# A change to a kernel

A Trainium2 kernel in Tile for eight cores. Each change is traced through the code before it is run; then its result is given, and at the end why.

## The inputs

From the reference program:

~~~python
kernel_name = 'mk_prb_d1_jaxref_r8_b5fa3d'
~~~

The reference program's inputs, by name, type and shape, before any split over the cores:

~~~text
L0_attn_x: bfloat16 [16, 256, 256]
L0_attn_gamma: bfloat16 [256]
L0_attn_beta: bfloat16 [256]
L0_attn_W1: bfloat16 [128, 256]
L0_attn_b1: bfloat16 [128]
L0_attn_W2: bfloat16 [64, 128]
L0_attn_b2: bfloat16 [64]
L0_attn_W3: bfloat16 [1, 64]
L0_attn_b3: bfloat16 [1]
L0_attn_Wqkv: bfloat16 [192, 256]
L0_attn_bqkv: bfloat16 [192]
L0_attn_Wout: bfloat16 [256, 64]
L0_attn_bout: bfloat16 [256]
L0_ffn_router: bfloat16 [256, 8]
L0_ffn_w_up_gate: bfloat16 [8, 256, 352]
L0_ffn_w_down: bfloat16 [8, 176, 256]
L0_ffn_shared_w_up_gate: bfloat16 [256, 1408]
L0_ffn_shared_w_down: bfloat16 [704, 256]
~~~

## The kernel

This version passes the check below.

~~~python
import concourse.bass as bass
from concourse import mybir
F32 = mybir.dt.float32
F16 = mybir.dt.float16
BF = mybir.dt.bfloat16
U16 = mybir.dt.uint16
ALU = mybir.AluOpType
AF = mybir.ActivationFunctionType
AX = mybir.AxisListType
EPS = 1e-5
CAP = 1280
NEG = -3.0e38
def input_shard_spec():
    return {"L0_attn_x": (("core_a", "core_b", "hbm"), None, None)}
def kernel(tc, ins, outs):
    nc = tc.nc
    V, S, G, T, Y = nc.vector, nc.scalar, nc.gpsimd, nc.tensor, nc.sync
    x = ins["L0_attn_x"]
    out = outs[0]
    groups = [list(range(8))]
    from contextlib import ExitStack
    es = ExitStack()
    C = es.enter_context(tc.sbuf_pool(name="const", bufs=1))
    W = es.enter_context(tc.sbuf_pool(name="work", bufs=2))
    PP = es.enter_context(tc.psum_pool(name="pp", bufs=2))
    PM = es.enter_context(tc.psum_pool(name="pm", bufs=3))
    PSM = es.enter_context(tc.psum_pool(name="psm", bufs=1))
    def col(name, n=128):
        return C.tile([n, 1], F32, name=name)
    xt = C.tile([128, 4, 256], BF, name="xt")
    xf = x[:, :, :].rearrange("b (h p) d -> p (b h) d", p=128)
    w1 = C.tile([128, 256], BF, name="w1")
    gb = C.tile([128, 2, 2], BF, name="gb")
    b1b = C.tile([128, 1], BF, name="b1b")
    b2b = C.tile([128, 1], BF, name="b2b")
    b3b = C.tile([128, 1], BF, name="b3b")
    w3b = C.tile([128, 1], BF, name="w3b")
    w2 = C.tile([64, 128], BF, name="w2")
    Y.dma_start(out=xt[:, 0, :], in_=xf[:, 0, :])
    S.dma_start(out=xt[:, 1, :], in_=xf[:, 1, :])
    Y.dma_start(out=w1[:], in_=ins["L0_attn_W1"][:, :])
    with nc.allow_non_contiguous_dma("tiny vectors"):
        S.dma_start(out=gb[:, 0, :], in_=ins["L0_attn_gamma"][:].rearrange("(a p) -> p a", p=128))
        Y.dma_start(out=b1b[:], in_=ins["L0_attn_b1"][:].unsqueeze(1))
        Y.dma_start(out=w2[:], in_=ins["L0_attn_W2"][:, :])
        S.dma_start(out=xt[:, 2:4, :], in_=xf[:, 2:4, :])
        for h in range(2):
            Y.dma_start(out=b2b[64 * h:64 * h + 64, :], in_=ins["L0_attn_b2"][:].unsqueeze(1))
        for h in range(2):
            Y.dma_start(out=w3b[64 * h:64 * h + 64, :], in_=ins["L0_attn_W3"][:, :].rearrange("a b -> b a"))
        Y.dma_start(out=b3b[:], in_=ins["L0_attn_b3"][:].partition_broadcast(128))
        Y.dma_start(out=gb[:, 1, :], in_=ins["L0_attn_beta"][:].rearrange("(a p) -> p a", p=128))
    rt = C.tile([128, 2, 8], BF, name="rt")
    Y.dma_start(out=rt[:], in_=ins["L0_ffn_router"][:, :].rearrange("(a p) e -> p a e", p=128))
    NF = 2112
    wg = C.tile([128, 2, NF], BF, name="wg")
    wu = C.tile([128, 2, NF], BF, name="wu")
    wd = C.tile([128, 17, 256], BF, name="wd")
    wug = ins["L0_ffn_w_up_gate"]
    sug = ins["L0_ffn_shared_w_up_gate"]
    for a in range(2):
        Y.dma_start(out=wg[:, a, 1408:NF], in_=sug[128 * a:128 * a + 128, 0:704])
        Y.dma_start(out=wu[:, a, 1408:NF], in_=sug[128 * a:128 * a + 128, 704:1408])
    wqkv = C.tile([64, 3, 256], BF, name="wqkv")
    Y.dma_start(out=wqkv[:], in_=ins["L0_attn_Wqkv"][:, :].rearrange("(t f) d -> f t d", f=64))
    bkv = C.tile([128, 3, 4], BF, name="bkv")
    with nc.allow_non_contiguous_dma("tiny vectors"):
        for g in range(8):
            Y.dma_start(
                out=bkv[16 * g:16 * g + 16, :, :],
                in_=ins["L0_attn_bqkv"][:].rearrange("(t s c) -> s t c", t=3, s=16))
    wo = C.tile([128, 2, 64], BF, name="wo")
    Y.dma_start(out=wo[:], in_=ins["L0_attn_Wout"][:, :].rearrange("(a p) k -> p a k", p=128))
    bo = C.tile([128, 256], BF, name="bo")
    Y.dma_start(out=bo[:], in_=ins["L0_attn_bout"][:].partition_broadcast(128))
    for a in range(2):
        Y.dma_start(out=wg[:, a, 0:1408].rearrange("p (e i) -> p e i", e=8),
                    in_=wug[:, 128 * a:128 * a + 128, 0:176].rearrange("e p i -> p e i"))
        Y.dma_start(out=wu[:, a, 0:1408].rearrange("p (e i) -> p e i", e=8),
                    in_=wug[:, 128 * a:128 * a + 128, 176:352].rearrange("e p i -> p e i"))
    Y.dma_start(out=wd[:, 0:11, :],
                in_=ins["L0_ffn_w_down"][:, :, :].rearrange("e i d -> (e i) d").rearrange("(t p) d -> p t d", p=128))
    Y.dma_start(out=wd[:, 11:16, :],
                in_=ins["L0_ffn_shared_w_down"][0:640, :].rearrange("(t p) d -> p t d", p=128))
    Y.dma_start(out=wd[0:64, 16, :], in_=ins["L0_ffn_shared_w_down"][640:704, :])
    PEe = mybir.EngineType.PE
    pe_order = ExitStack()
    pe_order.enter_context(tc.manual_schedule(engines={PEe}))
    act_order = ExitStack()
    act_order.enter_context(tc.manual_schedule(engines={mybir.EngineType.Activation}))
    setup = tc.manual_schedule(engines={mybir.EngineType.DVE, mybir.EngineType.Pool})
    setup.__enter__()
    ones = C.tile([128, 128], F32, name="ones")
    V.memset(ones[:], 1.0)
    wrm = C.tile([128, 512], BF, name="wrm")
    V.memset(wrm[:], 0.0)
    dum = C.tile([128, 1], F32, name="dum")
    S.activation(out=dum[:], in_=ones[:, 0:1], func=AF.Sqrt)
    idf = C.tile([128, 128], F32, name="idf")
    G.affine_select(out=idf[:], in_=ones[:], pattern=[[-1, 128]], compare_op=ALU.is_equal,
                    fill=0.0, base=0, channel_multiplier=1)
    idb = C.tile([128, 128], BF, name="idb")
    V.tensor_copy(out=idb[:], in_=idf[:])
    i2 = C.tile([128, 64], F16, name="i2")
    id16 = C.tile([128, 128], F16, name="id16")
    nid16 = C.tile([128, 128], F16, name="nid16")
    gmask = C.tile([128, 128], F16, name="gmask")
    ndiag = C.tile([128, 2, 256], F32, name="ndiag")
    one256 = W.tile([128, 256], F32, name="one256", tag="xh")
    onesb = C.tile([128, 128], BF, name="onesb")
    rtri = C.tile([128, 8, 8], F32, name="rtri")
    ltri = C.tile([128, 128], BF, name="ltri")
    wqz = C.tile([128, 2, 4, 240], F16, name="wqz")
    b3 = col("b3")
    V.tensor_copy(out=i2[0:64, :], in_=idf[0:64, 0:64])
    V.tensor_copy(out=i2[64:128, :], in_=idf[64:128, 64:128])
    V.tensor_copy(out=id16[:], in_=idf[:])
    V.tensor_scalar(out=nid16[:], in0=idf[:], scalar1=-1.0, scalar2=None, op0=ALU.mult)
    V.memset(one256[:], 1.0)
    V.memset(onesb[:], 1.0)
    gbf = C.tile([128, 2, 2], F32, name="gbf")
    for ih in range(2):
        G.affine_select(out=ndiag[:, ih, :], in_=one256[:], pattern=[[-1, 256]], compare_op=ALU.not_equal,
                        fill=0.0, base=128 * ih, channel_multiplier=1)
    gm1 = W.tile([128, 128], F32, name="gm1", tag="gm1", bufs=1)
    G.affine_select(out=gm1[:], in_=ones[:], pattern=[[-16, 8], [0, 16]], compare_op=ALU.is_ge,
                    fill=0.0, base=0, channel_multiplier=1)
    G.affine_select(out=gmask[:], in_=gm1[:], pattern=[[16, 8], [0, 16]], compare_op=ALU.is_ge,
                    fill=0.0, base=15, channel_multiplier=-1)
    G.affine_select(out=ltri[:], in_=ones[:], pattern=[[1, 128]], compare_op=ALU.is_gt,
                    fill=0.0, base=0, channel_multiplier=-1)
    G.affine_select(out=rtri[:].rearrange("p a b -> p (a b)"), in_=ones[:, 0:64], pattern=[[1, 8], [-1, 8]],
                    compare_op=ALU.is_gt, fill=0.0, base=0, channel_multiplier=0)
    G.tensor_copy(out=gbf[:, 0, :], in_=gb[:, 0, :])
    b1 = col("b1"); G.tensor_copy(out=b1[:], in_=b1b[:])
    G.memset(wqz[:], 0.0)
    b2 = col("b2"); G.tensor_copy(out=b2[:], in_=b2b[:])
    w3 = C.tile([128, 2], F16, name="w3")
    G.memset(w3[:], 0.0)
    G.tensor_copy(out=w3[0:64, 0:1], in_=w3b[0:64, :])
    pool_last = G.tensor_copy(out=w3[64:128, 1:2], in_=w3b[64:128, :])
    def warm(k):
        ps = PP.tile([128, 1024], F32, name="pwarm", tag="pp")
        for _ in range(k):
            T.matmul(out=ps[:, 0:512], lhsT=wrm[:, 0:128], rhs=wrm[:], start=True, stop=True)
    def mm(name, p=128, n=512, dt=F32):
        return PM.tile([p, n], dt, name=name, tag="mm")
    xht = C.tile([128, 2, 512], F32, name="xht")
    hneg = C.tile([128, 512], F32, name="hneg")
    hd = C.tile([128, 512, 2], F16, name="hd")
    u16 = C.tile([128, 512], F16, name="u16")
    c16 = C.tile([128, 512], F16, name="c16")
    mv = C.tile([128, 4, 2], F32, name="mv")
    rat = C.tile([128, 4], F32, name="rat")
    rp = C.tile([128, 2, 2, 2], F32, name="rp")
    sq = C.tile([128, 2, 2, 2], F32, name="sq")
    w1g = C.tile([128, 2, 128], F32, name="w1g")
    w2t = C.tile([128, 128], F16, name="w2t")
    w2n = C.tile([128, 64], F16, name="w2n")
    anchors = []
    def ln(b):
        st = W.tile([128, 2, 6], F32, name="st", tag="st")
        ve = W.tile([128, 2, 2], F32, name="ve", tag="ve")
        for v in range(2):
            u = 2 * b + v
            V.bn_stats(out=st[:, v, :], in_=xt[:, u, :])
            V.bn_aggr(out=mv[:, u, :], in_=st[:, v, :])
        m_ = mv[:, 2 * b:2 * b + 2, :]
        V.tensor_scalar(out=ve[:, :, 0:1], in0=m_[:, :, 1:2], scalar1=EPS, scalar2=None, op0=ALU.add)
        V.tensor_scalar(out=ve[:, :, 1:2], in0=m_[:, :, 1:2], scalar1=1.0 + EPS,
                        scalar2=EPS * EPS, op0=ALU.mult, op1=ALU.add)
        yield
        S.activation(out=sq[:, b], in_=ve[:], func=AF.Sqrt)
        V.reciprocal(out=rp[:, b], in_=sq[:, b])
        yield
        xh = W.tile([128, 2, 256], F32, name="xh", tag="xh")
        ps = mm(f"pxh{b}")
        for v in range(2):
            u = 2 * b + v
            V.tensor_scalar(out=xh[:, v, :], in0=xt[:, u, :], scalar1=mv[:, u, 0:1], scalar2=rp[:, b, v, 1:2],
                            op0=ALU.subtract, op1=ALU.mult)
            for a in range(2):
                T.transpose(out=ps[:, 256 * a + 128 * v:256 * a + 128 * v + 128],
                            in_=xh[:, v, 128 * a:128 * a + 128], identity=idf[:])
        yield
        bc = slice(256 * b, 256 * b + 256)
        V.tensor_copy(out=xht[:, 0, bc], in_=ps[:, 0:256])
        S.activation(out=xht[:, 1, bc], in_=ps[:, 256:512], func=AF.Copy)
        yield
        ps = mm(f"ph{b}", n=256)
        for a in range(2):
            T.matmul(out=ps[:], lhsT=w1g[:, a, :], rhs=xht[:, a, bc], start=(a == 0), stop=(a == 1))
        anchors.append(S.activation(out=u16[:, bc], in_=ps[:], func=AF.Identity, bias=b1[:], scale=1.0))
        anchors.append(V.tensor_scalar(out=hneg[:, bc], in0=ps[:], scalar1=-1.0, scalar2=None, op0=ALU.mult))
    def hid2(b):
        bc = slice(256 * b, 256 * b + 256)
        S.activation(out=hd[:, bc, :], in_=hneg[:, bc].unsqueeze(2).broadcast_to([128, 256, 2]), func=AF.Copy,
                     scale=-1.0)
        yield
        ps = mm(f"pc{b}", n=256)
        T.matmul(out=ps[:], lhsT=w2t[:], rhs=u16[:, bc], start=True, stop=True)
        S.activation(out=c16[:, bc], in_=ps[:], func=AF.Identity, bias=b2[:], scale=1.0)
    g0 = ln(0)
    next(g0)
    warm(5)
    next(g0)
    ps = mm("pw1", dt=BF, n=1024)
    for a in range(2):
        T.transpose(out=ps[:, 128 * a:128 * a + 128], in_=w1[:, 128 * a:128 * a + 128], identity=idb[:])
    for a in range(2):
        S.activation(out=w1g[:, a, :], in_=ps[:, 128 * a:128 * a + 128], func=AF.Copy, scale=gbf[:, 0, a:a + 1])
    warm(3)
    next(g0)
    warm(1)
    next(g0)
    for _ in g0:
        pass
    ps = mm("pw2", dt=BF, n=1024)
    T.transpose(out=ps[:, 0:64], in_=w2[:], identity=idb[0:64, 0:64])
    S.activation(out=w2t[:].rearrange("p (a f) -> p a f", a=2),
                 in_=ps[:, 0:64].unsqueeze(1).broadcast_to([128, 2, 64]), func=AF.Copy)
    S.activation(out=w2n[:], in_=ps[:, 0:64], func=AF.Copy, scale=-1.0)
    for _ in hid2(0):
        pass
    setup.__exit__(None, None, None)
    for a_ in (anchors[0], anchors[1], pool_last):
        es.enter_context(tc.issue_after(getattr(a_, "ins", a_)))
    def rows_ts(b, j0, pat):
        pt = W.tile([128, 8, 256], F16, name="pt", tag="pt", bufs=6)
        bc = slice(256 * b, 256 * b + 256)
        for rr, e in enumerate(pat):
            j = 256 * b + j0 + rr
            if e == "A":
                S.activation(out=pt[:, rr, :], in_=u16[:, bc], func=AF.Relu, bias=hneg[:, j:j + 1], scale=1.0)
            else:
                (G if e == "P" else V).tensor_scalar(out=pt[:, rr, :], in0=u16[:, bc], scalar1=hneg[:, j:j + 1],
                                                     scalar2=0.0, op0=ALU.add, op1=ALU.max)
        return pt
    def rows_s(c0, n, j0, nj):
        pt = W.tile([128, nj, n], F16, name="pts", tag="pts", bufs=4)
        G.tensor_tensor(out=pt[:], in0=u16[:, c0:c0 + n].unsqueeze(1).broadcast_to([128, nj, n]),
                        in1=hd[:, j0:j0 + nj, 0:1].broadcast_to([128, nj, n]), op=ALU.subtract)
        return pt
    def rows_s2(pt):
        V.tensor_scalar(out=pt[:], in0=pt[:], scalar1=0.0, scalar2=None, op0=ALU.max)
        return pt
    def rows_tt(c0, n, j0, nj):
        pt = W.tile([128, nj, n], F16, name="pt", tag="pt", bufs=6)
        V.tensor_tensor(
            out=pt[:].rearrange("p j (i c) -> p j i c", c=2),
            in0=u16[:, c0:c0 + n].rearrange("p (i c) -> p i c", c=2).unsqueeze(1).broadcast_to([128, nj, n // 2, 2]),
            in1=hd[:, j0:j0 + nj, :].unsqueeze(2).broadcast_to([128, nj, n // 2, 2]), op=ALU.min)
        return pt
    def layer2(pt, n, c0=None):
        m = 512 // n
        pp = PP.tile([128, 1024], F32, name="pp", tag="pp")
        ptv = pt[:].rearrange("p (s t) i -> p t s i", t=2)
        if c0 is not None:
            for bk in range(2):
                for t in range(2):
                    T.matmul(out=pp[64 * t:64 * t + 64, 512 * bk:512 * bk + 512], lhsT=i2[64 * bk:64 * bk + 64, :],
                             rhs=c16[64 * bk:64 * bk + 64, c0:c0 + n].unsqueeze(1).broadcast_to([64, m, n]),
                             start=True, stop=False)
        for bk in range(2):
            for t in range(2):
                T.matmul(out=pp[64 * t:64 * t + 64, 512 * bk:512 * bk + 512],
                         lhsT=w2t[:, 0:64] if c0 is None else w2n[:],
                         rhs=ptv[:, t, m * bk:m * bk + m, :], start=(c0 is None), stop=True)
        q = W.tile([128, 1024], F16, name="q", tag="q", bufs=5)
        if c0 is None:
            S.activation(out=q[:], in_=pp[:], func=AF.Relu, bias=b2[:], scale=1.0)
        else:
            S.activation(out=q[:], in_=pp[:], func=AF.Relu)
        return q
    def layer3(q, n, simp, j0, ih=0):
        for c in range(8):
            if n == 256:
                dst = simp[:, c % 2, j0 + 2 * (c // 2):j0 + 2 * (c // 2) + 2]
            else:
                dst = simp[:, ih, j0 + 2 * c:j0 + 2 * c + 2]
            T.matmul(out=dst, lhsT=q[:, 128 * c:128 * c + 128], rhs=w3[:], start=True, stop=True)
    base = C.tile([128, 4, 256], F32, name="base")
    xn0 = C.tile([128, 4, 256], BF, name="xn0")
    x0tb = C.tile([128, 2, 512], BF, name="x0tb")
    bcf = C.tile([128, 2, 4], F32, name="bcf")
    call = C.tile([128, 8, 8], F32, name="call")
    ee = C.tile([128, 4, 8], F32, name="ee")
    pos = C.tile([128, 4, 8], F32, name="pos")
    def x0():
        for u in range(4):
            V.tensor_scalar(out=xn0[:, u, :], in0=xt[:, u, :], scalar1=mv[:, u, 0:1],
                            scalar2=rp[:, u // 2, u % 2, 0:1], op0=ALU.subtract, op1=ALU.mult)
        rr = rp[:, :, :, 0:1].rearrange("p a b c -> p (a b c)")
        V.tensor_tensor(out=rat[:], in0=rr, in1=sq[:, :, :, 1:2].rearrange("p a b c -> p (a b c)"), op=ALU.mult)
        V.tensor_scalar(out=bcf[:, 0, :], in0=rr, scalar1=1.0, scalar2=None, op0=ALU.add)
        V.scalar_tensor_tensor(out=bcf[:, 1, :], in0=mv[:, :, 0], scalar=-1.0, in1=rr, op0=ALU.mult, op1=ALU.mult)
        V.tensor_copy(out=b3[:], in_=b3b[:])
        yield
        ps = mm("px0", dt=BF, n=1024)
        for a in range(2):
            for u in range(4):
                o = 512 * a + 128 * u
                T.transpose(out=ps[:, o:o + 128], in_=xn0[:, u, 128 * a:128 * a + 128], identity=idb[:])
        for a in range(2):
            S.activation(out=x0tb[:, a, :], in_=ps[:, 512 * a:512 * a + 512], func=AF.Copy)
    def base0():
        for u in range(4):
            G.tensor_scalar(out=base[:, u, :], in0=xt[:, u, :], scalar1=bcf[:, 0, u:u + 1],
                            scalar2=bcf[:, 1, u:u + 1], op0=ALU.mult, op1=ALU.add)
            yield
    cbp = C.tile([128, 11, 512], BF, name="cbp")
    cbd = nc.dram_tensor("cbd", [8, 512], BF)
    def router():
        rtf = C.tile([128, 2, 8], F32, name="rtf")
        V.tensor_copy(out=rtf[:], in_=rt[:])
        lg = C.tile([128, 4, 8], F32, name="lg")
        ps = mm("plg", p=8)
        for a in range(2):
            T.matmul(out=ps[:], lhsT=rtf[:, a, :], rhs=xht[:, a, :], start=(a == 0), stop=(a == 1))
        lgt = W.tile([8, 512], F32, name="lgt", tag="xh")
        S.activation(out=lgt[:], in_=ps[:], func=AF.Copy)
        yield
        ps = mm("plt", n=32)
        for u in range(4):
            T.transpose(out=ps[:, 8 * u:8 * u + 8], in_=lgt[:, 128 * u:128 * u + 128], identity=idf[0:8, 0:8])
        for u in range(4):
            V.tensor_scalar(out=lg[:, u, :], in0=ps[:, 8 * u:8 * u + 8], scalar1=rat[:, u:u + 1], scalar2=None,
                            op0=ALU.mult)
        top = C.tile([128, 4, 8], F32, name="top")
        rep = C.tile([128, 4, 8], F32, name="rep")
        for u in range(4):
            V.max(out=top[:, u, :], in_=lg[:, u, :])
        vfix = C.tile([128, 4, 8], F32, name="vfix")
        V.memset(vfix[:], NEG)
        V.tensor_copy(out=vfix[:, :, 0:2], in_=top[:, :, 0:2])
        for u in range(4):
            V.match_replace(out=rep[:, u, :], in_to_replace=vfix[:, u, :], in_values=lg[:, u, :], imm_value=NEG)
        sel01 = C.tile([128, 4, 8], F32, name="sel01")
        V.tensor_tensor(out=sel01[:], in0=rep[:], in1=lg[:], op=ALU.not_equal)
        selb = C.tile([128, 4, 8], BF, name="selb")
        V.tensor_copy(out=selb[:], in_=sel01[:])
        le = C.tile([128, 4, 8], F32, name="le")
        es_ = C.tile([128, 4], F32, name="es_")
        V.tensor_tensor(out=es_[:], in0=top[:, :, 0], in1=top[:, :, 1], op=ALU.add)
        V.scalar_tensor_tensor(out=le[:], in0=es_[:].unsqueeze(2).broadcast_to([128, 4, 8]), scalar=-0.5, in1=lg[:],
                               op0=ALU.mult, op1=ALU.add)
        yield
        S.activation(out=ee[:], in_=le[:], func=AF.Tanh)
        V.tensor_scalar(out=ee[:], in0=ee[:], scalar1=1.0, scalar2=0.5, op0=ALU.add, op1=ALU.mult)
        V.tensor_tensor(out=ee[:], in0=ee[:], in1=sel01[:], op=ALU.mult)
        yield
        ps = mm("ppos")
        for u in range(4):
            T.matmul(out=ps[:, 8 * u:8 * u + 8], lhsT=ltri[:], rhs=selb[:, u, :], start=True, stop=(u == 0))
            for k in range(u):
                T.matmul(out=ps[:, 8 * u:8 * u + 8], lhsT=onesb[:], rhs=selb[:, k, :], start=False, stop=(k == u - 1))
        for k in range(4):
            T.matmul(out=ps[:, 32:40], lhsT=onesb[:], rhs=selb[:, k, :], start=(k == 0), stop=(k == 3))
        V.tensor_copy(out=pos[:].rearrange("p u e -> p (u e)"), in_=ps[:, 0:32])
        cmine = C.tile([128, 8], F32, name="cmine")
        V.tensor_copy(out=cmine[:], in_=ps[:, 32:40])
        with tc.collective(replica_groups=groups, shared_outs=[call[:]], sems=1) as cc:
            (rs,) = cc.sems
            cc.remote_dma_broadcast_einops(call[:], cmine[:], remote_sem=rs, repeat="R p f -> S p R f")
            cc.wait_inc(rs, 16, acquire=[call[:]])
    def comb():
        pid = nc.vector.partition_id()
        cm = C.tile([128, 8, 8], F32, name="cm")
        V.tensor_tensor(out=cm[:], in0=call[:],
                        in1=rtri[:, bass.ds(pid, 1), :].rearrange("p a r -> p (a r)").unsqueeze(2).broadcast_to([128, 8, 8]),
                        op=ALU.mult)
        cb = C.tile([128, 8], F32, name="cb")
        V.tensor_reduce(out=cb[:], in_=cm[:].rearrange("p r e -> p e r"), axis=AX.X, op=ALU.add)
        V.tensor_tensor(out=pos[:], in0=pos[:], in1=cb[:].unsqueeze(1).broadcast_to([128, 4, 8]), op=ALU.add)
        V.scalar_tensor_tensor(out=ee[:], in0=pos[:], scalar=float(CAP), in1=ee[:], op0=ALU.is_lt, op1=ALU.mult)
        cbt = C.tile([8, 512], BF, name="cbt")
        yield
        yield
        ps = mm("pct", p=8)
        for u in range(4):
            T.transpose(out=ps[:, 128 * u:128 * u + 128], in_=ee[:, u, :], identity=idf[:])
        V.tensor_copy(out=cbt[:], in_=ps[:])
        yield
        Y.dma_start(out=cbd[:, :], in_=cbt[:])
        for e in range(8):
            lo = 176 * e
            while lo < 176 * e + 176:
                ft, p = lo // 128, lo % 128
                n = min(128 - p, 176 * e + 176 - lo)
                Y.dma_start(out=cbp[p:p + n, ft, :], in_=cbd[e, :].partition_broadcast(n))
                lo += n
    xnt16 = C.tile([128, 2, 512], F16, name="xnt16")
    bkvf = C.tile([128, 3, 4], F32, name="bkvf")
    wkr = C.tile([128, 2, 2, 4, 128], F16, name="wkr")
    kvt = C.tile([128, 2, 256, 8], F16, name="kvt")
    qq = C.tile([128, 4, 16, 4], F16, name="qq")
    wox = C.tile([128, 2, 4, 128], BF, name="wox")
    wor = C.tile([128, 4, 256], BF, name="wor")
    def tables_w():
        V.tensor_copy(out=gbf[:, 1, :], in_=gb[:, 1, :])
        V.tensor_copy(out=bkvf[:], in_=bkv[:])
        V.tensor_scalar(out=bkvf[:, 0, :], in0=bkvf[:, 0, :], scalar1=2.0 ** -0.5, scalar2=None, op0=ALU.mult)
        ps = mm("pwq", dt=BF, n=1024)
        for t in range(3):
            for a in range(2):
                o = (t * 2 + a) * 64
                T.transpose(out=ps[:, o:o + 64], in_=wqkv[:, t, 128 * a:128 * a + 128], identity=idb[0:64, 0:64])
        for a in range(2):
            V.tensor_scalar(out=wqz[:, a, :, 112:128], in0=ps[:, 64 * a:64 * a + 64].rearrange("p (s c) -> p c s", c=4),
                            scalar1=2.0 ** -0.5, scalar2=None, op0=ALU.mult)
            for t in range(2):
                o = (t * 2 + 2 + a) * 64
                S.activation(out=wkr[:, t, a].rearrange("p c (g s) -> p c g s", g=8),
                             in_=ps[:, o:o + 64].rearrange("p (s c) -> p c s", c=4).unsqueeze(2).broadcast_to([128, 4, 8, 16]),
                             func=AF.Copy)
            yield
    def xnt():
        for a in range(2):
            S.activation(out=xnt16[:, a, :], in_=xht[:, a, :], func=AF.Identity, bias=gbf[:, 1, a:a + 1],
                         scale=gbf[:, 0, a:a + 1])
            yield
    def tables_kv():
        for t in range(2):
            for cd in range(4):
                h2, d = cd // 2, cd % 2
                e = t * 4 + d * 2 + h2
                if cd % 2 == 0:
                    yield
                ps = mm(f"pkv{e}")
                for a in range(2):
                    T.matmul(out=ps[:], lhsT=wkr[:, t, a, cd, :], rhs=xnt16[:, a, :],
                             start=(a == 0), stop=(a == 1))
                S.activation(out=kvt[:, :, :, e].rearrange("p b j -> p (b j)"), in_=ps[:], func=AF.Identity,
                             bias=bkvf[:, 1 + t, cd:cd + 1], scale=1.0)
    def tables_q():
        ps = mm("pq")
        for cd in range(4):
            if cd % 2 == 0:
                yield
            for g in range(8):
                for a in range(2):
                    T.matmul(out=ps[:, 64 * cd:64 * cd + 64], lhsT=wqz[:, a, cd, 112 - 16 * g:240 - 16 * g],
                             rhs=xnt16[:, a, :].rearrange("p (u g r) -> p g u r", u=4, g=8)[:, g],
                             start=(g == 0 and a == 0), stop=(g == 7 and a == 1))
        yield
        for cd in range(4):
            e = (cd % 2) * 2 + cd // 2
            S.activation(out=qq[:, :, :, e], in_=ps[:, 64 * cd:64 * cd + 64].rearrange("p (u r) -> p u r", u=4),
                         func=AF.Identity, bias=bkvf[:, 0, cd:cd + 1], scale=1.0)
    def tables_x():
        for a in range(2):
            G.tensor_copy(out=wox[:, a].rearrange("p c (g s) -> p c g s", g=8),
                          in_=wo[:, a, :].rearrange("p (s c) -> p c s", c=4).unsqueeze(2).broadcast_to([128, 4, 8, 16]))
        yield
    def tables_o():
        for cd in range(4):
            if cd % 2 == 0:
                yield
            ps = mm(f"pwo{cd}", n=256)
            for a in range(2):
                T.matmul(out=ps[:, 128 * a:128 * a + 128], lhsT=wox[:, a, cd, :], rhs=idb[:],
                         start=True, stop=True)
            d, h2 = cd % 2, cd // 2
            S.activation(out=wor[:, d * 2 + h2, :], in_=ps[:, 0:256], func=AF.Copy)
    h2t = C.tile([128, 17, 512], BF, name="h2t")
    def ffn(ft, tail=False):
        n = 128 if ft < 16 else 64
        pg = mm("pg", p=n)
        pu = mm("pu", p=n)
        for ps_, w_ in ((pg, wg), (pu, wu)):
            for a in range(2):
                T.matmul(out=ps_[:], lhsT=w_[:, a, 128 * ft:128 * ft + n], rhs=x0tb[:, a, :],
                         start=(a == 0), stop=(a == 1))
        sg = W.tile([n, 512], BF, name="sg", tag="sg")
        S.activation(out=sg[:], in_=pg[:], func=AF.Silu)
        yield
        if ft < 11:
            hh = W.tile([n, 512], BF, name="hh", tag="hh")
            V.tensor_tensor(out=hh[:], in0=sg[:], in1=pu[:], op=ALU.mult)
            V.tensor_tensor(out=h2t[0:n, ft, :], in0=hh[:], in1=cbp[:, ft, :], op=ALU.mult)
        else:
            V.tensor_tensor(out=h2t[0:n, ft, :], in0=sg[:], in1=pu[:], op=ALU.mult)
    def ffn_down(u):
        ps = mm("pdn", n=256) if u < 1 else PP.tile([128, 1024], F32, name="pdn", tag="pp")
        for ft in range(17):
            n = 128 if ft < 16 else 64
            T.matmul(out=ps[:, 0:256], lhsT=h2t[0:n, ft, 128 * u:128 * u + 128], rhs=wd[0:n, ft, :],
                     start=(ft == 0), stop=False)
            if ft == 8:
                yield
        T.matmul(out=ps[:, 0:256], lhsT=onesb[0:1, :], rhs=bo[0:1, :], start=False, stop=True)
        finish(u, ps[:, 0:256])
    ot = C.tile([128, 4, 256], BF, name="ot")
    seen = set()
    seen_done = set()
    ov = out[:, :, :].rearrange("(r c) (h p) d -> p r (c h) d", c=2, p=128)
    def finish(u, ps):
        if u not in seen:
            seen.add(u)
            V.tensor_tensor(out=base[:, u, :], in0=base[:, u, :], in1=ps, op=ALU.add)
            return
        V.tensor_tensor(out=ot[:, u, :], in0=base[:, u, :], in1=ps, op=ALU.add)
        if u >= 2:
            lo = u
        elif seen_done.update([u]) is None and len(seen_done) == 2:
            lo, u = 0, 1
        else:
            return
        w = u + 1 - lo
        oa = W.tile([128, 8, w, 256], BF, name="oa", tag=("oa", "pts", "pt")[u - 1], bufs=(1, 4, 6)[u - 1])
        with tc.collective(replica_groups=groups, shared_outs=[oa[:]], sems=1) as cc:
            (rs,) = cc.sems
            cc.remote_dma_broadcast_einops(oa[:], ot[:, lo:u + 1, :], remote_sem=rs, repeat="R p c f -> S p R c f")
            cc.wait_inc(rs, 16, acquire=[oa[:]])
        for k in range(w):
            (Y if k % 2 else S).dma_start(out=ov[:, :, lo + k, :], in_=oa[:, :, k, :])
    def topk(u, simp):
        sims = [W.tile([128, 256], F32, name="sim0", tag="sim0")]
        for r in range(1, 4):
            sims.append(W.tile([128, 256], F32, name=f"sim{r}", tag=f"sim{r}", bufs=1) if u == 3 else sims[0])
        with tc.high_priority():
            V.scalar_tensor_tensor(out=sims[0][:], in0=simp[:, u % 2, :], scalar=b3[:], in1=ndiag[:, u % 2, :],
                                   op0=ALU.add, op1=ALU.mult)
        m8 = W.tile([128, 32], F32, name="m8", tag="m8")
        ix = W.tile([128, 32], U16, name="ix", tag="ix")
        ix4 = W.tile([128, 32], U16, name="ix4", tag="ix4")
        gt = W.tile([128, 400, 4], F32, name="gt", tag="gt")
        data = kvt[:, u // 2, :, :].bitcast(F32)
        for r in range(4):
            c = slice(8 * r, 8 * r + 8)
            V.max(out=m8[:, c], in_=sims[r][:])
            if u < 3:
                V.max_index(out=ix[:, c], in_max=m8[:, c], in_values=sims[r][:])
            if r < 3:
                V.match_replace(out=sims[r + 1][:], in_to_replace=m8[:, c], in_values=sims[r][:], imm_value=NEG)
            if u == 3:
                V.max_index(out=ix[:, c], in_max=m8[:, c], in_values=sims[r][:])
            if r == 1:
                V.tensor_scalar(out=ix4[:, 0:16], in0=ix[:, 0:16], scalar1=4.0, scalar2=None, op0=ALU.mult)
                G.indirect_copy(out=gt[:, 0:224, :], data=data, idxs=ix4[:, 0:14], i_know_this_is_slow=True)
        V.tensor_scalar(out=ix4[:, 16:26], in0=ix[:, 16:26], scalar1=4.0, scalar2=None, op0=ALU.mult)
        G.indirect_copy(out=gt[:, 224:400, :], data=data, idxs=ix4[:, 14:25], i_know_this_is_slow=True)
        return gt
    def attn(u, gt):
        gv = gt[:].bitcast(F16)
        t1 = W.tile([128, 25, 16, 4], F16, name="t1", tag="t1", bufs=1)
        g4 = gv.rearrange("p (t r) e -> p t r e", r=16)
        halves = ((0, 14), (14, 25))
        for lo, hi in halves:
            V.tensor_tensor(out=t1[:, lo:hi], in0=g4[:, lo:hi, :, 0:4],
                            in1=qq[:, u, :, :].unsqueeze(1).broadcast_to([128, hi - lo, 16, 4]), op=ALU.mult)
        t1v = t1[:].rearrange("p t r e -> p (t r) e")
        yield
        pss = []
        for lo, hi in halves:
            ps = mm("psc", n=448) if u < 3 else PP.tile([128, 1024], F32, name="psc", tag="pp")
            cols = slice(16 * lo, 16 * hi)
            n = 32 * (hi - lo)
            T.matmul(out=ps[:, 0:n], lhsT=id16[:], rhs=t1v[:, cols, 0:2], start=True, stop=False)
            T.matmul(out=ps[:, 0:n], lhsT=id16[:], rhs=t1v[:, cols, 2:4], start=False, stop=True)
            pss.append(ps)
        mx = W.tile([128, 3, 32], F16, name="mx", tag="mx")
        for h, (lo, hi) in enumerate(halves):
            V.tensor_reduce(out=mx[:, h, :], in_=pss[h][:, 0:32 * (hi - lo)].rearrange("p (t c) -> p c t", c=32),
                            axis=AX.X, op=ALU.max)
        V.tensor_tensor(out=mx[:, 2, :], in0=mx[:, 0, :], in1=mx[:, 1, :], op=ALU.max)
        t2 = W.tile([128, 400, 6], F16, name="t2", tag="t2", bufs=1)
        yield
        for h, (lo, hi) in enumerate(halves):
            n = 32 * (hi - lo)
            cols = slice(16 * lo, 16 * hi)
            T.matmul(out=pss[h][:, 0:n], lhsT=id16[:], rhs=t1v[:, cols, 0:2], start=True, stop=False)
            T.matmul(out=pss[h][:, 0:n], lhsT=id16[:], rhs=t1v[:, cols, 2:4], start=False, stop=False)
            T.matmul(out=pss[h][:, 0:n], lhsT=nid16[:], rhs=mx[:, 2:3, :].broadcast_to([128, hi - lo, 32]),
                     start=False, stop=True)
            S.activation(out=t2[:, 16 * lo:16 * hi, 4:6], in_=pss[h][:, 0:n].rearrange("p (n h) -> p n h", h=2),
                         func=AF.Exp)
            V.tensor_tensor(out=t2[:, 16 * lo:16 * hi, 0:4].rearrange("p n (d h) -> p n d h", d=2),
                            in0=gv[:, 16 * lo:16 * hi, 4:8].rearrange("p n (d h) -> p n d h", d=2),
                            in1=t2[:, 16 * lo:16 * hi, 4:6].unsqueeze(2).broadcast_to([128, 16 * (hi - lo), 2, 2]),
                            op=ALU.mult)
        yield
        tv = t2[:].rearrange("p (t r) e -> p t (r e)", r=16)
        pac = mm("pac", n=96)
        for k in range(25):
            T.matmul(out=pac[:], lhsT=id16[:], rhs=tv[:, k, :], start=(k == 0), stop=(k == 24))
        acc = pac[:].rearrange("p (r e) -> p r e", e=6)
        rl = W.tile([128, 16, 2], F32, name="rl", tag="rl")
        V.reciprocal(out=rl[:], in_=acc[:, :, 4:6])
        ao = W.tile([128, 4, 16], BF, name="ao", tag="ao")
        V.tensor_tensor(out=ao[:].rearrange("p (d h) r -> p r d h", d=2),
                        in0=acc[:, :, 0:4].rearrange("p r (d h) -> p r d h", d=2),
                        in1=rl[:].unsqueeze(2).broadcast_to([128, 16, 2, 2]), op=ALU.mult)
        ax = W.tile([128, 4, 8, 16], BF, name="ax", tag="ax")
        V.tensor_tensor(out=ax[:], in0=ao[:].unsqueeze(2).broadcast_to([128, 4, 8, 16]),
                        in1=gmask[:].rearrange("p (g r) -> p g r", r=16).unsqueeze(1).broadcast_to([128, 4, 8, 16]),
                        op=ALU.mult)
        yield
        ps = mm("pao", n=256)
        for cd in range(4):
            T.matmul(out=ps[:], lhsT=ax[:, cd].rearrange("p g r -> p (g r)"), rhs=wor[:, cd, :],
                     start=(cd == 0), stop=(cd == 3))
        finish(u, ps[:])
    bg = {}
    def at(n, f, *a):
        bg.setdefault(n, []).append((f, a))
    def ts(b, k, pat):
        return (lambda: rows_ts(b, 8 * k, pat), 256, None, b, 8 * k, 0)
    def sub(b, k):
        return (None, 256, None, b, 8 * k, 0)
    def sub16(u, j0):
        return (None, 128, None, u // 2, j0, u % 2)
    def tt(b, k):
        return (lambda: rows_tt(256 * b, 256, 256 * b + 8 * k, 8), 256, 256 * b, b, 8 * k, 0)
    def tt16(u, j0):
        return (lambda: rows_tt(128 * u, 128, 256 * (u // 2) + j0, 16), 128, 128 * u, u // 2, j0, u % 2)
    plan = [ts(0, 0, "DADDDADD"), tt(0, 1), tt(0, 2)]
    for k in range(3, 32):
        plan.append((tt(0, k), sub(0, k), ts(0, k, "DDADDDDD" if k < 12 else "DDDDDDDD"))[k % 3])
    for k in range(8):
        plan += [sub(1, 2 * k), ts(1, 2 * k + 1, "DADDADDD"),
                 (sub16 if k % 2 else tt16)(2, 128 + 16 * k)]
    for k in range(8):
        plan.append((sub16 if k in (1, 4) else tt16)(3, 128 + 16 * k))
    N = len(plan)
    U2 = N - 9
    at(1, ln, 1)
    at(5, tables_w)
    at(9, x0)
    at(11, hid2, 1)
    at(13, xnt)
    at(13, router)
    at(19, tables_kv)
    at(21, comb)
    at(31, tables_q)
    at(25, tables_x)
    at(37, tables_o)
    at(43, base0)
    for ft, n in zip([11, 12, 13, 14, 15, 16] + list(range(11)),
                     [15, 17, 19, 21, 25, 27, 29, 31, 33, 35, 37, 39, 41, 43, 45, 47, 49]):
        at(n, ffn, ft)
    at(53, lambda: at_attn(0))
    at(57, lambda: at_attn(1))
    at(51, ffn_down, 0)
    at(63, lambda: at_attn(2))
    gts = {}
    def tk(u, simp):
        with (tc.high_priority() if u > 2 else ExitStack()):
            gts[u] = topk(u, simp)
    def at_attn(u):
        yield from attn(u, gts[u])
    simps = {}
    def do_w3(n, q):
        _, nn, c0, b, j0, ih = plan[n]
        if b not in simps:
            simps[b] = PSM.tile([128, 2, 256], F32, name="simp", tag="simp")
        layer3(q, nn, simps[b], j0, ih)
        if n == 31:
            tk(0, simps[0])
            tk(1, simps[0])
        if n == U2:
            tk(2, simps[1])
    def step(gens, prio):
        left = []
        with tc.high_priority(offset=max(0, tc.cur_priority - prio)):
            for g in gens:
                try:
                    next(g)
                    left.append(g)
                except StopIteration:
                    pass
        return left
    live = []
    snap = []
    AHEAD, LATE = 4, 2
    subs = [n for n in range(N) if plan[n][0] is None]
    pts, raw, qs = {}, {}, {}
    def start_subs(k):
        while subs and (len(raw) < 4 or subs[0] <= k):
            n = subs.pop(0)
            _, nn, c0, b, j0, ih = plan[n]
            raw[n] = rows_s(256 * b + 128 * ih, nn, 256 * b + j0, 2048 // nn)
    for n in range(min(AHEAD, N)):
        if plan[n][0] is not None:
            pts[n] = plan[n][0]()
    start_subs(0)
    for n in range(N):
        snap.append(tc.cur_priority)
        if n == 30:
            act_order.close()
        m = n + AHEAD
        if m < N and plan[m][0] is not None:
            pts[m] = plan[m][0]()
        m = n + LATE
        if m in raw:
            with tc.high_priority(offset=max(0, tc.cur_priority - snap[max(0, m - AHEAD)]) if m < 32 else 0):
                pts[m] = rows_s2(raw.pop(m))
        qs[n] = layer2(pts.pop(n), plan[n][1], plan[n][2])
        start_subs(n)
        if n % 2:
            for m in (n - 3, n - 2):
                if m >= 0:
                    do_w3(m, qs.pop(m))
            live += [f(*a) for f, a in bg.get(n, [])]
            live = step(live, snap[max(0, n - 2)])
    do_w3(N - 2, qs.pop(N - 2))
    do_w3(N - 1, qs.pop(N - 1))
    tk(3, simps[1])
    a2, a3 = live[-1], at_attn(3)
    downs = [ffn_down(u) for u in range(1, 4)]
    def run(g):
        for _ in g:
            pass
    run(downs[0])
    for g in live[:-1]:
        run(g)
    next(a2)
    run(downs[1])
    next(a2)
    run(downs[2])
    next(a2)
    next(a3)
    next(a3)
    run(a2)
    next(a3)
    run(a3)
    pe_order.close()
    es.close()
~~~

## The check

Each version is built for the chip and then run in the instruction-level simulator with its race detector on. The run must end, and the outputs must be finite and agree with the reference within bounds. A version can fail by a data race, a semaphore race, a deadlock, NaN or inf, wrong values, a read of memory that it has not written, or a refusal by the build. The simulator fills memory that was never written with NaN and refuses most reads of bytes that still belong to an earlier tile. Tile gives a tile its slot at its first write; tiles of one tag take their slots in the order in which the code first writes them, while other ready work may be reordered; a deadlock over slots is found when the kernel is built.

## Change 1, to the kernel above

~~~diff
--- before.py
+++ after.py
@@ -717,10 +717,11 @@
     next(a2)
     run(downs[1])
     next(a2)
-    run(downs[2])
+    next(downs[2])
     next(a2)
     next(a3)
     next(a3)
+    run(downs[2])
     run(a2)
     next(a3)
     run(a3)
~~~

### Trace

1. The diff has one region, the closing sequence. Hunk line one: `run(downs[2])` becomes `next(downs[2])`, so `ffn_down(3)` stops at its `yield` after `ft == 8`. Hunk line two: `run(downs[2])` now stands after `next(a2)`, `next(a3)`, `next(a3)`. Touched: PSUM tag "pp" (`PP`, bufs=2), tag "mm" (`PM`, bufs=3), `base[:, 3]`, and the order of the TensorE stream. No shape or operand changes.

2. What does `ffn_down(3)` hold at its pause? The line is `ps = mm("pdn", n=256) if u < 1 else PP.tile([128, 1024], F32, name="pdn", tag="pp")`. With u=3 this is a "pp" tile. The nine matmuls of ft 0..8 write it, so it has its slot. Still to come are ft 9..16, the `onesb`/`bo` matmul with `stop=True`, and the read in `finish(3, ps[:, 0:256])`. The tile is released only after that read.

3. Where do `a2` and `a3` stand? The plan has 3 + 29 + 24 + 8 = 64 entries, so n=63 is the last trip and is odd. `at(63, lambda: at_attn(2))` is appended there and stepped once, which issues the `t1` products. `live[-1]` is therefore `a2`, paused before its psc tiles. The later `next(a2)` calls give, in turn, the psc matmuls and `mx`; then the second score pass with Exp; then, after the changed line, `pac`, `rl`, `ao` and `ax`.

4. Does `a2` meet the "pp" tag? For u=2 the line `ps = mm("psc", n=448) if u < 3 else PP.tile(...)` picks "mm". Its two psc tiles are read by Exp before `pac` is needed, and "mm" has three slots. That part can proceed with `pdn` paused.

5. First `next(a3)`: `t1` for u=3, on VectorE only, no PSUM. Second `next(a3)`: the loop over `halves` runs twice, each trip with a `PP.tile([128, 1024], F32, name="psc", tag="pp")`. Slots on these trips: earlier "pp" tiles (q inputs of `layer2`, pdn of u=1 and u=2) are finished by lines already written. `pdn` of u=3 holds one of the two slots. psc of half (0,14) takes the other with its first `id16` matmul. psc of half (14,25) needs a third.

6. Can psc of the first half be freed before the second is written? Its readers are the `tensor_reduce` into `mx`, and then, on the third `next(a3)`, further matmuls into `pss[h]` and the Exp. Those stand after `run(downs[2])` and `run(a2)`. In addition, that pass needs `mx[:, 2, :]`, the max over both halves, so it depends on the second half having been computed. That slot cannot come free first.

7. Can `pdn` of u=3 be freed first? Its remaining matmuls are written after the second `next(a3)`. TensorE is under `pe_order.enter_context(tc.manual_schedule(engines={PEe}))`, closed only by `pe_order.close()` at the very end, so its instructions keep the written order. The ft=9 matmul of `pdn` therefore stands behind the first matmul of the second psc, which stands behind the release of `pdn`. That is a closed cycle.

8. Could a larger pool break it? `PP` has bufs=2, and each [128, 1024] F32 tile is 4096 bytes per partition, two banks: 4 banks. `PM` takes 3 and `PSM` 1, total 8, which the Trainium skill's PSUM page gives as all there are. There is no third "pp" slot. In the earlier order `finish(3, ...)` read `pdn` before either psc, so two slots were enough.

9. Remaining place: `finish(3, ...)` is called first from `downs[2]` and then from `run(a3)`, so `seen` still makes the down result update `base` and the attention result send. `finish(2)` is reached from `run(a2)` after `downs[1]`. Both orders are kept, so values and collectives would be unaffected if the build got that far.

10. Weighing: the only fault found is the cycle of steps 5 to 7. It is certain on every schedule that keeps TensorE's written order, and it is met when slots are assigned, before any simulation. The forecast is a deadlock over the "pp" slots, found at the build.

Verdict before the run: it deadlocks (chance of passing: 3 in 100).

### Result

The version deadlocked.

~~~text
concourse.bass_interp.DeadlockException: Deadlock detected!
Tile psc_2433 (needed by I-2434, InstMatmult from kernel.py::559) is waiting for a slot of tag 'pp' of pool 'pp' (bufs=2); all of that tag's slots are held by pdn_2385, psc_2430.
If the tiles on a line above must be live at the same time, raise bufs= for their tag or give some of them another tag.
Core 0, ins I-2435, InstMatmult from kernel.py::560 deadlocked waiting for instruction I-2434, InstMatmult from kernel.py::559 to start in instruction I-2435
Core 0, ins I-2438, InstTensorReduce from kernel.py::564 deadlocked waiting for instruction I-2435, InstMatmult from kernel.py::560 to complete in instruction I-2438
Core 0, ins I-2439, InstTensorTensor from kernel.py::566 deadlocked waiting for instruction I-2438, InstTensorReduce from kernel.py::564 to complete in instruction I-2439
Core 0, ins I-2441, InstMatmult from kernel.py::487 deadlocked waiting for instruction I-2435, InstMatmult from kernel.py::560 to start in instruction I-2441
Core 0, ins I-2442, InstMatmult from kernel.py::487 deadlocked waiting for instruction I-2441, InstMatmult from kernel.py::487 to start in instruction I-2442
Core 0, ins I-2443, InstMatmult from kernel.py::487 deadlocked waiting for instruction I-2442, InstMatmult from kernel.py::487 to start in instruction I-2443
Core 0, ins I-2447, InstMatmult from kernel.py::487 deadlocked waiting for instruction I-2446, InstMatmult 
~~~

## Trying a fix

Steps 5 to 7 found it: psc_2433, needed by I-2434, is the second psc, and pdn_2385 and psc_2430 fill bufs=2 of 'pp'. The paused down product needs a slot elsewhere. Banks are full, so it moves to tag "mm", which keeps the split.

~~~diff
--- before.py
+++ after.py
@@ -482,5 +482,5 @@
             V.tensor_tensor(out=h2t[0:n, ft, :], in0=sg[:], in1=pu[:], op=ALU.mult)
     def ffn_down(u):
-        ps = mm("pdn", n=256) if u < 1 else PP.tile([128, 1024], F32, name="pdn", tag="pp")
+        ps = mm("pdn", n=256) if u in (0, 3) else PP.tile([128, 1024], F32, name="pdn", tag="pp")
         for ft in range(17):
             n = 128 if ft < 16 else 64
~~~

Both "pp" slots are now left to the two psc tiles of u=3. The new risk is tag "mm" with three slots: when pdn is written, the psc tiles of u=2 hold two at most, and their Exp reads are already written. Afterwards pdn stands beside pac, then pao, of u=2, at most three. The 256 columns fit one bank, and the total stays eight banks. No second cycle is seen, so a pass is likely. Chance of passing: 93 in 100.

The patched version passed the check.

The run confirms that the split closing order builds and passes with `pdn` of u=3 under "mm"; the patched version was not run on a chip. The patch cures the fault and keeps both changed places of the closing order. It gives up one "mm" slot beside `pac` and `pao` of u=2 until `finish(3, ...)` reads `pdn`. One `psc` of u=3 could likely move to "mm" instead, which no run tested.

## Why change 1 failed

The rule is that a tile keeps its slot until its last use is done. Where an engine keeps written order, work on it that is written behind its own write that waits for the slot cannot start first, so a last use that is that work or depends on it can never release the slot ahead of that write. Here the last use of `pdn` is the VectorE read in `finish`, which needs the TensorE matmuls from ft=9 on; the first `psc` is held because its later uses need `mx`, which needs the second `psc`. The slot rule comes from the check and the message, the order from the code. Before the change, `run(downs[2])` finished `pdn`, its read in `finish` included, ahead of either `psc`, so two slots were enough.

On a chip. The build stops while the instructions are being ordered, so no program exists and nothing reaches a chip.

The trace in hindsight. The forecast was right. Steps 5 to 7 decided it. The counts hold on recount: 3 + 29 + 24 + 8 = 64 plan entries, and 4 + 3 + 1 = 8 PSUM banks. Step 9's expectation that the values would be unaffected could not be tested on the failing version, which never got that far; the patched version keeps the same closing order and passed.

To carry over. When a generator is paused where it used to be run to its end, list the pool tiles that it and the other code still hold at the pause and add those that the code written before its resumption first writes under the same tag. If the sum exceeds bufs, check whether enough holders can be released before the waiting write, following both the data dependencies and the order of any engine held to written order.
